# A change to a kernel

A Trainium2 kernel in raw Bass. Each change is traced through the code before it is run; then its result is given, and at the end why.

## The inputs

From the reference program:

~~~python
kernel_name = 'mk_gnn_preln_d4_gnn_r16_dd00a3'
~~~

The reference program's inputs, by name, type and shape:

~~~text
x: float32 [3125, 160]
src: int32 [100000]
dst: int32 [100000]
edge_attr_16: float32 [100000, 16]
edge_attr_3: float32 [100000, 3]
edge_attr_4: float32 [100000, 4]
edge_attr_64: float32 [100000, 64]
edge_attr_8: float32 [100000, 8]
node_vec1: float32 [3125, 1]
L0_gnn_W_skip0: float32 [64, 96]
L0_gnn_W_skip1: float32 [32, 32]
L0_gnn_W_nl0: float32 [64, 64]
L0_gnn_W_nl1: float32 [32, 32]
L0_gnn_W_fc1: float32 [64, 64]
L0_gnn_W_fc2: float32 [64, 224]
L0_gnn_W_out_s: float32 [96, 96]
L0_gnn_W_out_v: float32 [128, 32]
L1_gnn_W_sc_s: float32 [64, 64]
L1_gnn_W_sc_v: float32 [32, 32]
L1_gnn_W1_s: float32 [64, 64]
L1_gnn_W1_v: float32 [32, 32]
L1_gnn_W2_s: float32 [96, 64]
L1_gnn_W2_v: float32 [96, 32]
L1_gnn_W3: float32 [96, 1]
L1_gnn_fcW1: float32 [8, 64]
L1_gnn_fcW2: float32 [64, 192]
L2_gnn_Wfc1: float32 [16, 64]
L2_gnn_Wfc2: float32 [64, 192]
L2_gnn_Wsc0: float32 [64, 64]
L2_gnn_Wsc1: float32 [32, 32]
L2_gnn_Wl1_0: float32 [64, 64]
L2_gnn_Wl1_1: float32 [32, 32]
L2_gnn_Wl2_s: float32 [96, 64]
L2_gnn_Wl2_v: float32 [96, 32]
L2_gnn_Wa: float32 [96, 1]
L3_gnn_gamma_s: float32 [64]
L3_gnn_beta_s: float32 [64]
L3_gnn_gamma_v: float32 [32]
L3_gnn_Ws_src: float32 [64, 64]
L3_gnn_Wv_src: float32 [32, 32]
L3_gnn_Ws_dst: float32 [64, 64]
L3_gnn_Wv_dst: float32 [32, 32]
L3_gnn_W_rbf: float32 [16, 224]
L3_gnn_W_alpha: float32 [96, 64]
L3_gnn_alpha_dot: float32 [1, 4, 16]
L3_gnn_Ws_val: float32 [96, 64]
L3_gnn_Wv_val: float32 [128, 32]
L3_gnn_Wg: float32 [64, 32]
L3_gnn_w2_ss: float32 [64]
L3_gnn_w2_sv: float32 [64]
L3_gnn_w2_vs: float32 [32]
L3_gnn_w2_vv0: float32 [32]
L3_gnn_w2_vv1: float32 [32]
L3_gnn_Ws_vlin: float32 [96, 64]
L3_gnn_Wv_vlin: float32 [128, 32]
L3_gnn_Wps: float32 [64, 64]
L3_gnn_Wpv: float32 [32, 32]
~~~

## The kernel

This version passes the check below. Parts that the changes do not touch are left out, as marked.

~~~python
import itertools
import math
from contextlib import ExitStack
import concourse.bass as bass
from concourse import mybir
ALU = mybir.AluOpType
ACT = mybir.ActivationFunctionType
AX = mybir.AxisListType.X
F32 = mybir.dt.float32
I32 = mybir.dt.int32
I16 = mybir.dt.int16
P = 128
NODES, DIM = 3125, 160
SLOTS = 25
# ... lines 15 to 17 left out
TILES = 784
GROUP = 4
GROUPS = TILES // GROUP
QT, QK = 112, 7
UNITS = TILES // 2
WINDOWS = SLOTS
HALF = 13
HALVES = ((0, HALF), (HALF, SLOTS))
MORE = WINDOWS - 1
# ... lines 27 to 32 stand in the diff
AHEAD = 5
ZERO_AT = 18432 - 480
SP_WEIGHTS = 32
RUN_BANKS = (2, 3, 3, 3)
TURN_BANKS = (0, 1, 4, 5)
# ... lines 38 to 41 left out
SPEC = {
    0: dict(k=64, w=224, f=480, vec=128, table=160, out_s=96, skip=192),
    1: dict(k=8, w=192, f=384, vec=96, table=160, out_s=64, skip=160),
    2: dict(k=16, w=192, f=385, vec=96, table=160, out_s=64, skip=160),
    3: dict(k=16, w=224, f=164, vec=32, table=160, out_s=64, skip=160),
# ... lines 47 to 50 left out
    def step(self):
        self.n += 1
        return 1
# ... lines 54 to 62 left out
def unrolled(count, stages):
    ahead, behind = min(lag for lag, _ in stages), max(lag for lag, _ in stages)
    for i in range(ahead, count + behind):
        for lag, stage in stages:
            if 0 <= i - lag < count:
                stage(i - lag)
def among_first(g, n):
    return isinstance(g, int) and g < n
def build(nc, a, out, layers=(0, 1, 2, 3)):
    with ExitStack() as ctx:
# ... lines 73 to 89 left out
        aux = sb("aux", [P, ALL_TILES, 5])
        src_i = sb("src_i", [P, ALL_TILES], I32)
        dst_i = sb("dst_i", [P, TILES], I32)
        src_f = sb("src_f", [P, ALL_TILES])
        in_window = sb("in_window", [P, ALL_TILES])
        window_i = sb("window_i", [P, UNITS], I32)
        unit_i = sb("unit_i", [P, MORE], I32)
# ... lines 97 to 100 left out
        ident = sb("ident", [P, P])
        lower = sb("lower", [P, P])
        spare = sb("spare", [P, 1])
        lane = sb("lane", [P, 1])
# ... lines 105 to 128 left out
        wt = {}
# ... lines 130 to 137 left out
        weight("rbf", 48, 224)
        for l in range(4):
            weight(f"in_s{l}", 64, 160 if l == 0 else 128)
            weight(f"in_v{l}", 96, 192)
        weight("out_s0", 96, 96)
        weight("out_v0", 128, 32)
        for l in (1, 2):
            weight(f"out_s{l}", 96, 64)
            weight(f"out_v{l}", 96, 32)
            weight(f"out_a{l}", 96, 1)
# ... lines 148 to 161 left out
        w2 = sb("w2", [P, 3])
        phase = sem("phase")
        dve_own, act_own, pool_own = sem("dve_own"), sem("act_own"), sem("pool_own")
        loaded, zero_made, zeroed = sem("loaded"), sem("zero_made"), sem("zeroed")
# ... lines 166 to 172 stand in the diff
            "attr_in0", "attr_in1", "key_in0", "hid_mm", "hid_out", "fc_mm", "fc_out", "keys_read", "turned_keys",
            "rows_mm", "edges_done", "run_mm", "run_out", "weights_scaled",
            "scalars_in0", "scalars_in1", "hidden_mm", "hidden_out", "weights_mm", "rows_out", "messages_done",
            "sums_mm", "sums_added", "acc_zeroed", "acc_whole", "acc_turned", "acc_in_sbuf", "acc_mm", "acc_out",
# ... lines 177 to 187 left out
        s = type("Signals", (), one)
# ... lines 189 to 278 left out
        B = border_views()
# ... lines 280 to 309 left out
        def setup_views():
# ... lines 311 to 313 left out
            v.firstI = g(UNITS, dt=I32)
            v.window, v.one, v.is_lower = g(UNITS), g(UNITS), g(UNITS)
            v.j, v.n2, v.r = g(TILES), g(TILES), g(TILES)
            v.e3 = g(TILES * 3)
            v.e4 = g(TILES * 4)
            v.dst = g(TILES)
# ... lines 320 to 326 stand in the diff
            assert g.used() <= ZERO_AT
            v.zero = work[:, ZERO_AT:ZERO_AT + 480]
            return v
        U = setup_views()
        def group_rows(d):
            return d.rearrange("(g p t) f -> g p (t f)", t=GROUP, p=P)
        def arrived(g, n):
            return 16 * min(g // n + 1, GROUPS // n) + 32 * max(0, (g - GROUPS) // n + 1)
# ... lines 335 to 353 left out
        def _(sp):
            n = 0
            def load(dst, src):
                nonlocal n
                sp.dma_start(dst, src).then_inc(loaded, 16)
                n += 16
            sp.dma_start(x[:], a["x"].rearrange("(j p) c -> p j c", p=P)).then_inc(s.x_in, 16)
# ... lines 361 to 371 left out
            sp.wait_ge(s.blocks_zeroed, 1)
            for l, (_, _, f_v, k_v) in enumerate(INPUT_MAPS):
                for i in range(3):
                    for k, key in enumerate((f_v, k_v)):
                        c0 = 96 * k + V * i
# ... lines 377 to 383 left out
            for table in src_sum:
                sp.dma_start(table.rearrange("(p r) f -> p r f", p=P),
                             U.zero.unsqueeze(1).broadcast_to([P, TABLE_ROWS // P, 480])).then_inc(zeroed, 16)
# ... lines 387 to 394 left out
            def table_out(l):
                tables = ((node_table[l], fore[:, 0:SLOTS * DIM].rearrange("p (j c) -> p j c", j=SLOTS)),) if l < 3 else \
                    ((src_table[0:ROWS], fore[:, 0:SLOTS * DIM].rearrange("p (j c) -> p j c", j=SLOTS)), (dst_table, skip[:, :, 0:DIM]))
                for j0, j1 in HALVES:
                    sp.wait_ge(s.h_out, l * SLOTS + j1)
                    for table, rows in tables:
                        sp.dma_start(table.rearrange("(j p) c -> p j c", p=P)[:, j0:j1, :], rows[:, j0:j1, :]).then_inc(s.table_done, 16)
                sp.wait_ge(s.table_done, (32, 64, 128)[l - 1])
            attrs64 = a["edge_attr_64"]
            def edge_scalars(g):
# ... lines 405 to 410 left out
                else:
                    for i in range(2):
                        unit = more[2 * (g - GROUPS) + i]
# ... lines 414 to 416 left out
            def edge_keys(g):
# ... lines 418 to 424 left out
                else:
                    for i in range(2):
                        unit = more[2 * (g - GROUPS) + i]
# ... lines 428 to 430 left out
            def scalars(l):
                attrs, k = a[("", "edge_attr_8", "edge_attr_16")[l]], SPEC[l]["k"]
                at = (l - 1) * ALL_GROUPS
                def stage(g):
# ... lines 435 to 440 left out
                    else:
                        for i in range(2):
                            unit = more[2 * (g - GROUPS) + i]
# ... lines 444 to 463 left out
            if 3 in layers:
                table_out(3)
                barrier(sp, "sp")
                def rbf(g):
# ... lines 468 to 489 left out
                sp.wait_ge(s.border_rows, 16 * MORE)
                sp.dma_start(src_table[ROWS:ROWS + MORE * P].rearrange("(k p) c -> p k c", p=P), T.border).then_inc(s.border_kept, 16)
                unrolled(GROUPS, [(0, lambda g: rbf(g) if g >= 2 else None), (-2, lambda g: dst_keys(g) if g >= 2 else None), (5, keep_h)])
                sp.wait_ge(s.h_kept0, 16 * (GROUPS // 2))
                sp.wait_ge(s.h_kept1, 16 * (GROUPS // 2))
# ... lines 495 to 500 left out
                def load_h(g):
# ... lines 502 to 508 left out
                    else:
                        for i in range(2):
                            unit = more[2 * (g - GROUPS) + i]
# ... lines 512 to 514 left out
                unrolled(ALL_GROUPS, [(0, load_h)])
# ... lines 516 to 525 left out
        def _(pool):
# ... lines 527 to 529 left out
            last_src_row = pool.to_reg(ROWS + MORE * P - 1)
            def gather(dst, table, idx, bound):
                return pool.indirect_dma_start(dst, None, table, bass.IndirectOffsetOnAxis(ap=idx, axis=0),
                                               bounds_check=bound, oob_is_err=True)
            nc.gpsimd.memset(U.zero, 0.0).then_inc(pool_own, own.step())
            nc.gpsimd.memset(ident[:], 0.0).then_inc(pool_own, own.step())
            nc.gpsimd.memset(lower[:], 1.0).then_inc(pool_own, own.step())
            nc.gpsimd.iota(U.columnI, pattern=[[1, P]], base=0, channel_multiplier=0).then_inc(pool_own, own.step())
            nc.gpsimd.iota(U.trashI, pattern=[[0, 2]], base=ROWS, channel_multiplier=1).then_inc(pool_own, own.step())
            pool.wait_ge(pool_own, own.n)
            nc.gpsimd.affine_select(out=ident[:], in_=ident[:], compare_op=ALU.not_equal, fill=1.0, base=0,
                                        pattern=[[-1, P]], channel_multiplier=1).then_inc(pool_own, own.step())
            nc.gpsimd.affine_select(out=lower[:], in_=lower[:], compare_op=ALU.is_gt, fill=0.0, base=0,
                                        pattern=[[-1, P]], channel_multiplier=1).then_inc(pool_own, own.step())
# ... lines 544 to 549 stand in the diff
                        pool.wait_ge(s.messages_done, (l - 1) * ALL_GROUPS + g - DEPTH + 1)
                    for t in range(GROUP):
                        e = g * GROUP + t
                        gather(W.got[:, g % DEPTH, t, :], node_table[l], src_i[:, e:e + 1], last_row).then_inc(
                            got[l][g % DEPTH], 16)
                return stage
            def scatter(g):
                for t in range(GROUP):
# ... lines 558 to 560 left out
                    pool.wait_ge(s.run_out, e + 1)
                    pool.indirect_dma_start(
                        src_sum[t], bass.IndirectOffsetOnAxis(ap=put_i[:, e:e + 1], axis=0),
# ... lines 564 to 567 left out
            unrolled(ALL_GROUPS, [(0, scatter)])
            barrier(pool, "pool")
            for l in (1, 2):
# ... lines 571 to 573 left out
                unrolled(ALL_GROUPS, [(0, gathers_by_src(l))])
                barrier(pool, "pool")
            if 3 in layers:
# ... lines 577 to 579 left out
                pool.wait_ge(s.border_src_in, 16 * MORE)
# ... lines 581 to 599 left out
        def _(act):
# ... lines 601 to 606 left out
            def function(t, v, of, by=1.0):
                asked["functions"] += 1
                act.wait_ge(s.function_asked, asked["functions"])
                act.activation(t, v, of, scale=by).then_inc(s.function_done, 1)
# ... lines 611 to 646 left out
            act.sem_inc(s.weights_ready, 2)
# ... lines 648 to 650 left out
            def features(l):
                at = l * SLOTS
                def stage(j):
# ... lines 654 to 657 left out
                    if l < 3:
                        act.activation(Nv.h[:, b, 0:S], x[:, j, 0:S], ACT.Relu, bias=stats[:, 1, j:j + 1], scale=stats[:, 0, j:j + 1])
                        act.activation(Nv.h[:, b, S:DIM].rearrange("p (i m) -> p m i", i=3),
                                       x[:, j, S:DIM].rearrange("p (m i) -> p m i", i=3), ACT.Relu,
                                       bias=stats[:, 1, j:j + 1], scale=stats[:, 0, j:j + 1]).then_inc(s.h_ready, 1)
                    else:
                        act.activation(Nv.h[:, b, :], fore[:, j * DIM:(j + 1) * DIM], ACT.Copy).then_inc(s.h_ready, 1)
                return stage
            def features_turned(l):
                at = l * SLOTS
                def stage(j):
# ... lines 669 to 673 left out
                    if l < 3:
                        act.activation(Nv.hT[0:64, buffer, 0, :], scalars, ACT.Copy)
                        act.activation(Nv.hT[0:96, buffer, 1, :], vectors, ACT.Copy).then_inc(s.h_in_sbuf, 1)
                    else:
                        act.activation(Nv.hT[0:64, buffer, 0, :], scalars, ACT.Identity, bias=beta_s[:], scale=gamma_s[:])
                        act.activation(Nv.hT[0:96, buffer, 1, :], vectors, ACT.Copy, scale=gamma_v[:]).then_inc(s.h_in_sbuf, 1)
# ... lines 680 to 685 left out
            def relu_out(g):
# ... lines 687 to 691 left out
            def fc_out(g):
# ... lines 693 to 695 left out
                for i in range(2):
                    act.wait_ge(s.fc_mm, 2 * g + i + 1)
                    act.activation(E.w[:, b, 2 * i:2 * i + 2, :].rearrange("p t c -> p (t c)"), bank[:, 1, 0:448], ACT.Copy).then_inc(s.fc_out, 1)
            def run_out(g):
                b, f = g % 2, SPEC[0]["f"]
                for t in range(GROUP):
# ... lines 702 to 705 left out
                    act.activation(E.run[:, b, t * f:(t + 1) * f], bank[:, 6 + n % 2, 0:f], ACT.Copy).then_inc(s.run_out, 1)
            def hidden_out(l):
                at = (l - 1) * ALL_GROUPS
                def stage(g):
# ... lines 710 to 713 left out
                    act.activation(W.hid[0:64, b, :], bank[0:64, 0, :], ACT.Silu,
                                   scale=(8 ** -0.5, 0.25)[l - 1]).then_inc(s.hidden_out, 1)
# ... lines 716 to 728 left out
            def sums_turned(l):
                at = l * SLOTS
                vec, top = SPEC[l]["vec"], 64 if l == 3 else 96
                def stage(j):
# ... lines 733 to 737 left out
                    act.activation(Nv.hT[0:vec, buffer, 1:4, :], bank[0:vec, turn, 128:512].rearrange("p (i n) -> p i n", i=3),
                                   ACT.Copy).then_inc(s.acc_in_sbuf, 1)
                return stage
            def sums_out(l):
                conv = conv_view(l)
                def stage(j):
                    place = post_places(l, j)[1]
                    act.wait_ge(s.acc_mm, l * SLOTS + j + 1)
                    by = {1: attr, 2: rcnt}[l][:, j:j + 1] if l in (1, 2) else 1.0
                    act.activation(conv[:, j, :], bank[:, place, 0:OUT_WIDTH[l]], ACT.Copy, scale=by).then_inc(s.acc_out, 1)
# ... lines 748 to 797 left out
            def root_among(j):
                if j == 9:
                    root(U.j, U.n2)
            unrolled(SLOTS, [(-1, features(0)), (0, root_among), (0, features_turned(0))])
            act.wait_ge(s.gate_weights_mm, 1)
            act.activation(wt["val_s"][:, 0:32], bank[0:96, 0, 0:32], ACT.Copy).then_inc(act_own, own.step())
# ... lines 804 to 810 stand in the diff
            after_first()
            for l in (1, 2):
                barrier(act, "act")
                unrolled(ALL_GROUPS, [(-1, rows_by_y0(l)), (-3, hidden_out(l))])
                barrier(act, "act")
                if l == 1:
                    after_second()
            if 3 in layers:
# ... lines 819 to 821 left out
                def m1_turned(h):
                    act.wait_ge(s.m1_turned, h + 1)
                    act.activation(T.t1[:, h % 2], bank[:, 2:4, 0:384], ACT.Copy).then_inc(s.m1_in_sbuf, 1)
                def weights_by_y0_3(h):
                    b, at = h // 2 % 2, h % 2 * 2
                    act.wait_ge(s.w3_mm, h + 1)
                    for t in range(2):
                        act.activation(T.w[:, b, at + t, 0:96], bank[:, t, 0:96], ACT.Copy,
                                       scale=y[:, h * 2 + t:h * 2 + t + 1, 0])
                    act.activation(T.w[:, b, at:at + 2, 96:224], bank[:, 0:2, 96:224], ACT.Copy).then_inc(s.w3_out, 1)
                def dst_rows_out(h):
# ... lines 833 to 836 left out
                    act.activation(T.rows[:, g % AHEAD, at:at + 2, :].rearrange("p t c -> p (t c)"), dst_rows_mm(),
                                   ACT.Copy).then_inc(s.gd_out, 1)
                def turns(h):
                    if h % 2 == 0:
# ... lines 841 to 844 left out
                        act.activation(T.turns[:, g % 3].rearrange("p t (r i) -> p t r i", r=3), windows_of_y, ACT.Copy).then_inc(s.turns_out, 1)
                def values_out(h):
# ... lines 847 to 850 left out
                    act.activation(T.cv[:, b, at:at + 2], c1[:, :, 96:292], ACT.Copy).then_inc(s.values_read, 1)
                def by_y0(h):
                    b, at = h // 2 % 2, h % 2 * 2
                    act.wait_ge(s.sigmoid_out, h + 1)
                    for t in range(2):
                        last = act.activation(T.f2[:, b, at + t, 0:64], T.f2[:, b, at + t, 96:160], ACT.Copy,
                                              scale=y[:, h * 2 + t:h * 2 + t + 1, 0])
                    last.then_inc(s.values_out, 1)
                def m2_turned(h):
                    act.wait_ge(s.m2_turned, h + 1)
                    act.activation(T.t2[:, h % 2], bank[:, 2:4, 0:384], ACT.Copy).then_inc(s.m2_in_sbuf, 1)
                def linear_out(h):
# ... lines 863 to 868 left out
                    act.activation(T.c2[:, b, at:at + 2], c2[:, :, 64:192], ACT.Copy).then_inc(s.linear_out, 1)
# ... lines 870 to 872 left out
                for k in range(QK):
                    act.wait_ge(s.scores_turned, 1)
                    act.sem_inc(s.scores_turned, -1)
                    act.activation(C.aT[0:QT, k], bank[0:QT, k % 2, :].rearrange("p (h n) -> p h n", h=4), ACT.Copy).then_inc(s.scores_in_sbuf, 1)
                act.wait_ge(s.scores_shifted, 1)
                act.sem_inc(s.scores_shifted, -1)
                act.activation(aux[:, 0:TILES, 0:4], aux[:, 0:TILES, 0:4], ACT.Exp).then_inc(act_own, own.step())
# ... lines 880 to 882 left out
                def spread(g):
# ... lines 884 to 889 left out
                    act.activation(P2.spread[:, b].rearrange("p t (h c) -> p t h c", h=4),
                                   weights.unsqueeze(3).broadcast_to([P, GROUP, 4, 8]), ACT.Copy).then_inc(s.p2_spread, 1)
                def places(g):
# ... lines 893 to 895 left out
                    act.activation(P2.msg[:, b, :, 160:164], aux[:, g * GROUP:(g + 1) * GROUP, 0:4], ACT.Copy)
                    for t in (2, 3):
                        e = g * GROUP + t
                        act.activation(P2.away[:, b, t - 2, :], column[:], ACT.Abs, bias=in_window[:, e:e + 1], scale=-1.0).then_inc(act_own, own.step())
                    act.wait_ge(act_own, own.n)
                    act.activation(P2.sel[:, b, 2:4], P2.away[:, b], ACT.Relu, bias=unity[:], scale=-1.0).then_inc(s.p2_places, 1)
                unrolled(ALL_GROUPS, [(-1, spread), (0, places)])
# ... lines 903 to 908 left out
        def _(pe):
            def features_turns(l):
                def stage(j):
# ... lines 912 to 915 left out
                    for i, (c0, w) in enumerate([(0, 64), (64, 96)]):
                        last = nc.tensor.transpose(bank[0:w, turn, i * P:(i + 1) * P], Nv.h[:, j % 4, c0:c0 + w], ident[:])
                    last.then_inc(s.h_turned, 1)
                return stage
            def features_products(l):
                def stage(j):
                    _, place, buffer, deep = prep_places(l, j)
                    pe.wait_ge(s.h_in_sbuf, l * SLOTS + j + 1)
# ... lines 924 to 929 stand in the diff
                        both = o[:, 0:320].rearrange("p (a c) -> p a c", a=2)
                        to_s, to_v = both[:, :, 0:S], both[:, :, S:DIM]
                    nc.tensor.matmul(to_s, Nv.hT[0:64, buffer, 0, :], wt[f"in_s{l}"][:], start=True, stop=True)
                    nc.tensor.matmul(to_v, Nv.hT[0:96, buffer, 1, :], wt[f"in_v{l}"][:], start=True, stop=True).then_inc(s.h_mm, 1)
                return stage
            warmed = itertools.count(1)
            def products_on_x(count):
                for _ in range(count):
                    nc.tensor.matmul(bank[:, OUT_BANKS[3], 0:480], ident[:], x[:, 0:3, :].rearrange("p j c -> p (j c)"),
# ... lines 939 to 942 left out
            def prep(l):
# ... lines 944 to 946 left out
                unrolled(HALF, [(0, turns), (2, products)])
                pe.wait_ge(s.h_out, l * SLOTS + HALF)
                warm()
                unrolled(SLOTS - HALF, [(0, lambda i: turns(HALF + i)), (2, lambda i: products(HALF + i))])
# ... lines 951 to 956 left out
            def edge_weights(i):
                def stage(g):
                    b = g % 2
                    pe.wait_ge(s.hid_out, g + 1)
                    if g or i:
                        pe.wait_ge(s.fc_out, 2 * g + i)
                    for t in range(2):
                        at = (2 * i + t) * P
                        last = nc.tensor.matmul(bank[:, 1, t * 224:(t + 1) * 224], E.hid[0:64, b, at:at + P], wt["fc2_0"][:],
                                                start=True, stop=True)
                    last.then_inc(s.fc_mm, 1)
                return stage
            table = fore[:, 0:SLOTS * DIM].rearrange("p (j c) -> p j c", c=DIM)
            held = [pe.alloc_register(f"pe_held{i}") for i in range(16)]
            def window_rows(u):
# ... lines 972 to 976 left out
                window = pe.snap(held[u % 16], min_val=0, max_val=WINDOWS - 1)
# ... lines 978 to 988 left out
            def sums(g):
                b, f = g % 2, SPEC[0]["f"]
                pe.wait_ge(s.edges_done, g + 1)
                for t in range(GROUP):
                    n = g * GROUP + t
                    if n >= 2:
                        pe.wait_ge(s.run_out, n - 1)
# ... lines 996 to 1052 left out
            def sums_products(l):
                vec, out_s = SPEC[l]["vec"], SPEC[l]["out_s"]
# ... lines 1055 to 1079 left out
            pe.wait_ge(s.weights_ready, 2)
            unrolled(SLOTS, [(0, features_turns(0)), (2, features_products(0))])
            nc.tensor.matmul(bank[0:96, 0, 0:32], val_sT[:], wt["gate"][:], start=True, stop=True).then_inc(s.gate_weights_mm, 1)
# ... lines 1083 to 1093 left out
            if 3 in layers:
# ... lines 1095 to 1121 left out
                def dst_rows(h):
# ... lines 1123 to 1130 left out
                    for t in range(2):
                        window = pe.snap(held[(2 * h + t) % 16], min_val=0, max_val=WINDOWS - 1)
# ... lines 1133 to 1221 left out
        def _(dve):
# ... lines 1223 to 1254 left out
            for l in range(4):
                V_.memset(wt[f"in_v{l}"][:], 0.0).then_inc(dve_own, c.step())
# ... lines 1257 to 1260 left out
            dve.sem_inc(s.blocks_zeroed, 1)
            dve.wait_ge(zero_made, 2)
            V_.tensor_copy(column[:], U.columnI).then_inc(dve_own, c.step())
            V_.tensor_copy(spare[:], U.trashI[:, 0:1]).then_inc(dve_own, c.step())
            V_.memset(U.one, 1.0).then_inc(dve_own, c.step())
            V_.memset(unity[:], 1.0).then_inc(dve_own, c.step())
            dve.wait_ge(dve_own, c.n)
            V_.tensor_scalar(U.lane, spare[:], 1.0, -float(ROWS), ALU.mult, ALU.add).then_inc(dve_own, c.step())
            V_.tensor_scalar(lane[:], spare[:], 1.0, -float(ROWS), ALU.mult, ALU.add).then_inc(dve_own, c.step())
# ... lines 1270 to 1293 left out
            def norm(l, j0, j1, among=None):
# ... lines 1295 to 1301 left out
                if l == 3:
# ... lines 1303 to 1325 left out
                    inverse_root(stats[:, 4, j0:j1], V, 1e-5, stats[:, 8, j0:j1], stats[:, 9, j0:j1])
                    for i in range(3):
                        tt(nv[:, :, V * i:V * (i + 1)], hv[:, :, i:3 * V:3], bc(stats[:, 4, j0:j1], 2, V), ALU.mult).then_inc(dve_own, c.step())
                        dve.wait_ge(dve_own, c.n)
                dve.wait_ge(dve_own, c.n)
                dve.sem_inc(s.normed, 1)
            def rows_out(l):
                def stage(j):
                    dve.wait_ge(s.h_mm, l * SLOTS + j + 1)
# ... lines 1335 to 1340 stand in the diff
                        V_.tensor_copy(skip[:, j, 96:192], o[:, 256:352]).then_inc(s.h_out, 1)
                    elif l < 3:
                        V_.tensor_scalar(row, o[:, 0:DIM], attr[:, j:j + 1], None, ALU.mult)
                        V_.tensor_scalar(skip[:, j, 0:DIM], o[:, DIM:2 * DIM], attr[:, j:j + 1], None, ALU.mult).then_inc(s.h_out, 1)
                    else:
                        V_.tensor_copy(row, o[:, 0:DIM])
                        V_.tensor_copy(skip[:, j, 0:DIM], o[:, DIM:2 * DIM]).then_inc(s.h_out, 1)
                return stage
            dve.wait_ge(s.x_in, 16)
# ... lines 1350 to 1352 left out
            def rows_to_sbuf(count):
                for j in itertools.islice(mapped, count):
                    out_0(j)
            dve.wait_ge(loaded, LOADS)
            V_.tensor_copy(U.narrow[0:QT], U.wide[0:QT]).then_inc(s.keys_narrowed, 1)
            V_.tensor_copy(U.narrow_dst[0:QT], U.wide_dst[0:QT]).then_inc(s.keys_narrowed, 1)
            V_.tensor_copy(src_f[:, 0:TILES], src_i[:, 0:TILES]).then_inc(dve_own, c.step())
            V_.tensor_copy(U.dst, dst_i[:]).then_inc(dve_own, c.step())
            rows_to_sbuf(1)
            e4 = U.e4.rearrange("p (t c) -> p t c", c=4)
            V_.tensor_copy(y[:, 0:TILES, 0:4], e4).then_inc(dve_own, c.step())
            rows_to_sbuf(1)
            V_.tensor_copy(y[:, 0:TILES, 4:6], e4[:, :, 1:3]).then_inc(dve_own, c.step())
            rows_to_sbuf(1)
            V_.tensor_scalar(window_i[:], U.firstI, 7, 31, ALU.logical_shift_right, ALU.bitwise_and).then_inc(dve_own, c.step())
            dve.wait_ge(dve_own, c.n)
            e3 = U.e3.rearrange("p (t i) -> p t i", i=3)
# ... lines 1370 to 1376 stand in the diff
            inverse_root(U.n2, 3.0, 0.0, U.j, U.r)
            rows_to_sbuf(3)
            tt(aux[:, 0:TILES, 0:3], e3, bc(U.n2, 2, 3), ALU.mult).then_inc(dve_own, c.step())
            rows_to_sbuf(2)
            dve.wait_ge(dve_own, c.n)
            V_.tensor_copy(aux[:, 0:TILES, 3:5], aux[:, 0:TILES, 0:2]).then_inc(dve_own, c.step())
            rows_to_sbuf(1)
            def by_unit(table):
# ... lines 1385 to 1396 stand in the diff
            V_.scalar_tensor_tensor(U.shift, column[:, 1:1 + MORE], -float(P), U.none, ALU.mult, ALU.add).then_inc(dve_own, c.step())
            dve.wait_ge(dve_own, c.n)
            V_.tensor_copy(unit_i[:], U.before).then_inc(dve_own, c.step())
            V_.tensor_scalar(place[:, 0:UNITS], U.window, float(P), None, ALU.mult).then_inc(dve_own, c.step())
            V_.tensor_scalar(place[:, UNITS:UNITS + MORE], U.shift, -1.0, None, ALU.mult).then_inc(dve_own, c.step())
            dve.wait_ge(dve_own, c.n)
            V_.tensor_scalar(place[:], place[:], U.lane, None, ALU.add).then_inc(dve_own, c.step())
            dve.wait_ge(dve_own, c.n)
            held = [dve.alloc_register(f"dve_held{i}") for i in range(32)]
            def hold(values, most):
                dve.load(held[0:values.shape[1]], values)
# ... lines 1408 to 1423 stand in the diff
            dve.wait_ge(s.weights_ready, 1)
            def scale(name, by, c0=0, c1=None):
                w = wt[name]
# ... lines 1427 to 1448 stand in the diff
            tt(U.j[0:96, 0:64], wt["val_s"][:, 96:160], alpha_dot[0:96], ALU.mult).then_inc(dve_own, c.step())
            dve.wait_ge(dve_own, c.n)
            V_.tensor_reduce(wt["val_s"][:, 160:164], U.j[0:96, 0:64].rearrange("p (h c) -> p h c", h=4), AX, ALU.add).then_inc(dve_own, c.step())
            dve.wait_ge(dve_own, c.n)
            scale("val_s", 0.2, 160, 164)
# ... lines 1454 to 1461 left out
            def prep(l):
                for j0, j1 in HALVES:
                    norm(l, j0, j1)
                unrolled(SLOTS, [(0, rows_out(l))])
            def select(g, to):
                return tt(to, bc(in_window[:, g * GROUP:(g + 1) * GROUP], 2, P), bc(column[:], 1, GROUP), ALU.is_equal)
            def keys_by_place(g):
                b = g % 2
                dve.wait_ge(keys_in[g % DEPTH], arrived(g, DEPTH))
                if g >= 2:
                    dve.wait_ge(s.rows_mm, g - 1)
                for t in range(GROUP):
                    u = 2 * g + t // 2
# ... lines 1475 to 1480 stand in the diff
                if g >= 2:
                    dve.wait_ge(s.run_mm, GROUP * (g - 1))
                for t in range(GROUP):
                    V_.tensor_scalar(E.sel[:, b, t, :], keys[:, t, :], own_keys[:, t:t + 1], None, ALU.is_equal).then_inc(dve_own, c.step())
                for t in range(GROUP):
                    V_.scalar_tensor_tensor(E.first[:, t, :], keys[:, t, :], own_keys[:, t:t + 1],
                                            lower[:], ALU.is_equal, ALU.mult, accum_out=E.cnt[:, t:t + 1]).then_inc(
# ... lines 1488 to 1490 left out
                xs, xv = rows[:, :, 0:S], rows[:, :, S:DIM].rearrange("p t (i c) -> p t i c", c=V)
# ... lines 1492 to 1494 left out
                sh = aux[:, g * GROUP:(g + 1) * GROUP, :]
                def wv(c0):
                    return bc(w[:, :, c0:c0 + V], 2, 3)
                dve.wait_ge(s.rows_mm, g + 1)
                tt(t1, xv, bc(sh[:, :, 0:3], 3, V), ALU.mult).then_inc(dve_own, c.step())
                dotted = c.n
                dve.wait_ge(s.fc_out, 2 * g + 2)
# ... lines 1502 to 1504 left out
                V_.tensor_scalar(E.cnt, E.cnt, 1.0, None, ALU.is_lt).then_inc(dve_own, c.step())
                tt(u1[:, :, 0:2, :], xv[:, :, 1:3, :], bc(sh[:, :, 2:4], 3, V), ALU.mult).then_inc(dve_own, c.step())
# ... lines 1507 to 1509 left out
                tt(u1[:, :, 2:3, :], xv[:, :, 0:1, :], bc(sh[:, :, 4:5], 3, V), ALU.mult).then_inc(dve_own, c.step())
# ... lines 1511 to 1516 left out
                tt(u2[:, :, 0:1, :], xv[:, :, 2:3, :], bc(sh[:, :, 1:2], 3, V), ALU.mult).then_inc(dve_own, c.step())
# ... lines 1518 to 1520 left out
                tt(u2[:, :, 1:3, :], xv[:, :, 0:2, :], bc(sh[:, :, 2:4], 3, V), ALU.mult).then_inc(dve_own, c.step())
# ... lines 1522 to 1530 left out
            def window(l, u):
# ... lines 1532 to 1540 left out
            def border_tiles():
# ... lines 1542 to 1545 left out
                V_.memset(B.one, 1.0).then_inc(dve_own, c.step())
                yield
                done()
                V_.tensor_copy(B.window, tile_window_i[:]).then_inc(dve_own, c.step())
                yield
                done()
                V_.tensor_scalar(src_f[:, 0:TILES], B.window, float(P), lane[:], ALU.mult, ALU.add).then_inc(dve_own, c.step())
                yield
                for k in range(MORE):
                    done()
                    V_.scalar_tensor_tensor(B.lower, B.window, float(k + 1), B.one, ALU.is_lt, ALU.mult,
                                            accum_out=B.before[:, k:k + 1]).then_inc(dve_own, c.step())
                    yield
                done()
                V_.tensor_copy(B.src, src_i[:, 0:TILES]).then_inc(dve_own, c.step())
                V_.tensor_scalar(B.none, B.before, 0.5, 8192.0, ALU.is_lt, ALU.mult).then_inc(dve_own, c.step())
                yield
                done()
                V_.tensor_scalar(B.before, B.before, -1.0, 0.0, ALU.add, ALU.max).then_inc(dve_own, c.step())
                V_.scalar_tensor_tensor(B.shift, column[:, 1:1 + MORE], -float(P), B.none, ALU.mult, ALU.add).then_inc(dve_own, c.step())
                yield
                done()
                V_.tensor_copy(B.tile_i, B.before).then_inc(dve_own, c.step())
                V_.tensor_scalar(B.row, column[:, 0:MORE], float(P), lane[:], ALU.mult, ALU.add).then_inc(dve_own, c.step())
                yield
                done()
                V_.tensor_scalar(B.row, B.row, float(ROWS), None, ALU.add).then_inc(dve_own, c.step())
                for k in range(MORE):
# ... lines 1574 to 1577 left out
                    V_.tensor_copy(border_src_i[:, k:k + 1], src_i[:, bass.ds(at, 1)]).then_inc(dve_own, c.step())
                    V_.tensor_copy(border_dst_i[:, k:k + 1], dst_i[:, bass.ds(at, 1)]).then_inc(dve_own, c.step())
# ... lines 1580 to 1584 left out
                tt(B.dst, B.dst, B.shift, ALU.add).then_inc(dve_own, c.step())
# ... lines 1586 to 1590 left out
                V_.scalar_tensor_tensor(B.mask, B.dst, float(P), B.inside, ALU.is_lt, ALU.mult).then_inc(dve_own, c.step())
# ... lines 1592 to 1594 left out
                tt(B.row, B.row, B.mask, ALU.mult).then_inc(dve_own, c.step())
                yield
                for k in range(MORE):
# ... lines 1598 to 1602 left out
                    V_.tensor_scalar(here, here, B.rest[:, k:k + 1], B.row[:, k:k + 1], ALU.mult, ALU.add).then_inc(dve_own, c.step())
# ... lines 1604 to 1606 left out
            def edges_by_window(l):
                f, at = SPEC[l]["f"], (l - 1) * ALL_GROUPS
                def add(u):
                    if u == 0:
                        dve.wait_ge(s.acc_zeroed, l)
                    to = window(l, u)
                    dve.wait_ge(s.sums_mm, 2 * at + u + 1)
                    tt(to, to, bank[:, 5 + u % 3, 0:f], ALU.add).then_inc(s.sums_added, 1)
                def stage(g):
# ... lines 1616 to 1632 left out
                    tt(t1, xv, bc(yy[:, :, 1:4], 3, V), ALU.mult).then_inc(dve_own, c.step())
# ... lines 1634 to 1662 left out
                dve.wait_ge(s.sums_added, 2 * at + 2 * ALL_GROUPS - 2)
                add(2 * ALL_GROUPS - 2)
                dve.wait_ge(s.sums_added, 2 * at + 2 * ALL_GROUPS - 1)
# ... lines 1666 to 1668 left out
            def add_to_x(res, j0, j1):
                xs = x[:, j0:j1, :]
                tt(xs[:, :, 0:S], xs[:, :, 0:S], res[:, :, 0:S], ALU.add).then_inc(dve_own, c.step())
                for i in range(3):
                    tt(xs[:, :, S + i:DIM:3], xs[:, :, S + i:DIM:3], res[:, :, S + V * i:S + V * (i + 1)], ALU.add).then_inc(dve_own, c.step())
                dve.wait_ge(dve_own, c.n)
            def tail(l, j0, j1, among=None):
                dve.wait_ge(s.acc_out, l * SLOTS + j1)
                conv, res, kept = conv_view(l)[:, j0:j1, :], big[:, j0:j1, :], skip[:, j0:j1, :]
                if l == 0:
# ... lines 1679 to 1681 left out
                    for i in range(3):
                        tt(res[:, :, S + V * i:S + V * (i + 1)], conv[:, :, 96 + V * i:128 + V * i], kept[:, :, S:96], ALU.mult).then_inc(dve_own, c.step())
# ... lines 1684 to 1687 left out
                elif l == 1:
# ... lines 1689 to 1699 left out
                    for _ in range(2):
# ... lines 1701 to 1704 left out
                        V_.tensor_scalar(turns[:, 6:8, :], turns[:, 2:4, :], -0.5, None, ALU.is_lt).then_inc(dve_own, c.step())
# ... lines 1706 to 1754 left out
            def sums_whole(l):
# ... lines 1756 to 1762 left out
                if l == 3:
# ... lines 1764 to 1768 left out
                    for lo in range(0, 160, V):
                        part = acc[:, :, lo:lo + V].rearrange("p j (h c) -> p j h c", h=4)
                        tt(part, part, bc(Nv.rden, 3, 8), ALU.mult).then_inc(dve_own, c.step())
# ... lines 1772 to 1804 left out
            if 3 in layers:
# ... lines 1806 to 1809 left out
                def nine_products(v, g):
                    tt(nine.rearrange("p t (r i) c -> p t r i c", r=3), bc(v, 2, 3),
                       bc(T.turns[:, g % 3].rearrange("p t (r i) -> p t r i", r=3), 4, V), ALU.mult).then_inc(dve_own, c.step())
# ... lines 1813 to 1994 left out
                for k, taken in enumerate(hold(unit_i[0:1, 0:MORE], UNITS - 1)):
                    unit, to = taken(), TILES + 2 * k
# ... lines 1997 to 1999 left out
                def add3(u):
                    if u == 0:
                        dve.wait_ge(s.acc_zeroed, 3)
                    to = window(3, u)
# ... lines 2004 to 2095 left out
~~~

## The check

Each version is built for the chip and then run in the instruction-level simulator with its race detector on. The run must end, and the outputs must be finite and agree with the reference within bounds. A version can fail by a data race, a semaphore race, a deadlock, NaN or inf, wrong values, a read of memory that it has not written, or a refusal by the build. The simulator fills memory that was never written with NaN and refuses most reads of bytes that still belong to an earlier tile.

## Change 1, to the kernel above

~~~diff
--- before.py
+++ after.py
@@ -27,6 +27,7 @@
 ALL_TILES = TILES + 2 * MORE
 ALL_GROUPS = ALL_TILES // GROUP
 PAD_NODE = ROWS - 1
+COUNTED = 9
 S, V = 64, 32
 CHAINS = 4
 DEPTH = 4
@@ -166,7 +167,7 @@
         moved = sem("moved")
         weights_in = sem("weights_in")
         one = {n: sem(n) for n in (
-            "x_in", "blocks_zeroed", "weights_ready", "gate_weights_mm",
+            "counts_ready", "borders_copied", "weights_scaled_early", "x_in", "blocks_zeroed", "weights_ready", "gate_weights_mm",
             "keys_narrowed", "root_asked", "root_done", "table_in",
             "norm_ends", "normed", "h_ready", "h_turned", "h_in_sbuf", "h_mm", "h_out", "table_done", "sum_ready", "x_ready",
             "function_asked", "function_done",
@@ -320,7 +321,7 @@
             v.wide = g(QK, P, dt=I32)
             v.narrow = g(QK * P // 2).bitcast(I16).rearrange("p (k n) -> p k n", k=QK)
             v.columnI, v.trashI = g(P, dt=I32), g(2, dt=I32)
-            v.before, v.none, v.shift = g(MORE), g(MORE), g(MORE)
+            v.before, v.none, v.shift, v.by_lane, v.lower_units, v.next_lane = g(MORE), g(MORE), g(MORE), g(MORE), g(1), g(1)
             v.wide_dst = g(QK, P, dt=I32)
             v.narrow_dst = g(QK * P // 2).bitcast(I16).rearrange("p (k n) -> p k n", k=QK)
             v.lane = g(1)
@@ -544,6 +545,31 @@
             pool.wait_ge(pool_own, own.n)
             pool.sem_inc(pool_own, own.reset())
             pool.sem_inc(zero_made, 2)
+            def scale(w, by):
+                nc.gpsimd.tensor_scalar(w, w, by, None, ALU.mult).then_inc(s.weights_scaled_early, 1)
+                scale.n += 1
+            scale.n = 0
+            r3, r2 = 3 ** -0.5, 2 ** -0.5
+            pool.wait_ge(s.weights_ready, 1)
+            for l in (1, 2):
+                scale(wt[f"fc2_{l}"][:], 0.125)
+            scale(wt["fc2_0"][:, 160:192], r3)
+            scale(wt["fc2_0"][:, 192:224], r2)
+            for l in (1, 2):
+                scale(wt[f"in_s{l}"][:], 0.125)
+                scale(wt[f"in_v{l}"][:], 32 ** -0.5)
+                down = 96 ** -0.5 * (10 ** -0.5 if l == 1 else 1.0)
+                for w in ("out_s", "out_v"):
+                    scale(wt[f"{w}{l}"][:], down)
+                scale(wt[f"out_a{l}"][:], down * (0.1 if l == 1 else 1.0))
+            for row in (0, 32):
+                for by, c0 in ((r3, 160), (r2, 192)):
+                    pool.wait_ge(s.weights_scaled_early, scale.n)
+                    scale(wt["rbf"][row:row + 16, c0:c0 + V], by)
+            pool.wait_ge(s.weights_scaled_early, scale.n)
+            for l in (1, 2):
+                scale(wt[f"fc2_{l}"][:, 160:192], r3)
+            pool.wait_ge(s.weights_scaled_early, scale.n)
             def gathers_by_src(l):
                 def stage(g):
                     if g >= DEPTH:
@@ -804,7 +830,21 @@
             act.wait_ge(act_own, own.n)
             act.sem_inc(act_own, own.reset())
             barrier(act, "act")
-            unrolled(ALL_GROUPS, [(0, run_out), (-2, fc_out), (-3, relu_out)])
+            units = [act.alloc_register(f"act_unit{k}") for k in range(MORE)]
+            act.load(units, unit_i[0:1, 0:MORE])
+            def border_units(g):
+                k = g - 8
+                if not 0 <= k < MORE:
+                    return
+                unit, to = act.snap(units[k], min_val=0, max_val=UNITS - 1), TILES + 2 * k
+                for table in (src_i, src_f):
+                    act.activation(table[:, to:to + 2], table[:, 0:TILES].rearrange("p (u t) -> p u t", t=2)[:, bass.ds(unit, 1), :]
+                                   .rearrange("p o t -> p (o t)"), ACT.Copy).then_inc(s.borders_copied, 1)
+                for table in (y, aux):
+                    act.activation(table[:, to:to + 2, :].rearrange("p t c -> p (t c)"),
+                                   table[:, 0:TILES, :].rearrange("p (u t) c -> p u (t c)", t=2)[:, bass.ds(unit, 1), :]
+                                   .rearrange("p o c -> p (o c)"), ACT.Copy).then_inc(s.borders_copied, 1)
+            unrolled(ALL_GROUPS, [(0, run_out), (-2, fc_out), (-3, relu_out), (0, border_units)])
             for t in range(GROUP):
                 act.wait_ge(put[t], ALL_GROUPS * 16)
             barrier(act, "act")
@@ -924,6 +964,9 @@
                     if j >= deep:
                         pe.wait_ge(s.h_out, l * SLOTS + j - deep + 1)
                     o = bank[:, place, :]
+                    if l == 0 and j == COUNTED:
+                        pe.wait_ge(s.counts_ready, 1)
+                        nc.tensor.matmul(o[:, 400:400 + MORE], U.one[:, 0:P], U.by_lane, start=True, stop=True)
                     if l == 0:
                         to_s, to_v = o[:, 0:160], o[:, 160:352]
                     else:
@@ -1335,6 +1378,8 @@
                     o = bank[:, prep_places(l, j)[1], :]
                     row = fore[:, j * DIM:(j + 1) * DIM]
                     if l == 0:
+                        if j == COUNTED:
+                            V_.tensor_copy(U.before, o[:, 400:400 + MORE]).then_inc(dve_own, c.step())
                         V_.tensor_copy(row[:, 0:S], o[:, 0:64])
                         V_.tensor_copy(row[:, S:DIM], o[:, 160:256])
                         V_.tensor_copy(skip[:, j, 0:96], o[:, 64:160])
@@ -1370,7 +1415,12 @@
             tt(aux[:, 0:TILES, 0:3], e3, e3, ALU.mult).then_inc(dve_own, c.step())
             rows_to_sbuf(2)
             V_.tensor_copy(U.window, window_i[:]).then_inc(dve_own, c.step())
-            dve.wait_ge(dve_own, c.n)
+            V_.tensor_scalar(U.next_lane, U.lane, 1.0, None, ALU.add).then_inc(dve_own, c.step())
+            dve.wait_ge(dve_own, c.n)
+            V_.scalar_tensor_tensor(U.is_lower, U.window, U.next_lane, U.one, ALU.is_lt, ALU.mult,
+                                    accum_out=U.lower_units).then_inc(dve_own, c.step())
+            dve.wait_ge(dve_own, c.n)
+            V_.tensor_scalar(U.by_lane, ident[:, 0:MORE], U.lower_units, None, ALU.mult).then_inc(s.counts_ready, 1)
             V_.tensor_reduce(U.n2, aux[:, 0:TILES, 0:3], AX, ALU.add).then_inc(dve_own, c.step())
             rows_to_sbuf(2)
             dve.wait_ge(dve_own, c.n)
@@ -1385,12 +1435,8 @@
                 return table.rearrange("p (u t) -> p u t", t=2)
             V_.scalar_tensor_tensor(by_unit(in_window[:, 0:TILES]), bc(U.window, 2, 2), -float(P), by_unit(U.dst),
                                     ALU.mult, ALU.add).then_inc(dve_own, c.step())
-            for k in range(MORE):
-                V_.scalar_tensor_tensor(U.is_lower, U.window, float(k + 1), U.one, ALU.is_lt, ALU.mult,
-                                        accum_out=U.before[:, k:k + 1]).then_inc(dve_own, c.step())
-                if k % 2:
-                    rows_to_sbuf(1)
-                dve.wait_ge(dve_own, c.n)
+            rows_to_sbuf(SLOTS)
+            dve.wait_ge(dve_own, c.n)
             V_.tensor_scalar(U.none, U.before, 0.5, 8192.0, ALU.is_lt, ALU.mult).then_inc(dve_own, c.step())
             dve.wait_ge(dve_own, c.n)
             V_.tensor_scalar(U.before, U.before, -1.0, 0.0, ALU.add, ALU.max).then_inc(dve_own, c.step())
@@ -1408,16 +1454,6 @@
                 return [(lambda r=r: dve.snap(r, min_val=0, max_val=most)) for r in held[0:values.shape[1]]]
             for k, taken in enumerate(hold(unit_i[0:1, 0:MORE], UNITS - 1)):
                 unit, to = taken(), TILES + 2 * k
-                V_.tensor_copy(src_i[:, to:to + 2], by_unit(src_i[:, 0:TILES])[:, bass.ds(unit, 1), :]
-                               .rearrange("p o t -> p (o t)")).then_inc(dve_own, c.step())
-                V_.tensor_copy(y[:, to:to + 2, :].rearrange("p t c -> p (t c)"),
-                               y[:, 0:TILES, :].rearrange("p (u t) c -> p u (t c)", t=2)[:, bass.ds(unit, 1), :]
-                               .rearrange("p o c -> p (o c)")).then_inc(dve_own, c.step())
-                V_.tensor_copy(src_f[:, to:to + 2], by_unit(src_f[:, 0:TILES])[:, bass.ds(unit, 1), :]
-                               .rearrange("p o t -> p (o t)")).then_inc(dve_own, c.step())
-                V_.tensor_copy(aux[:, to:to + 2, :].rearrange("p t c -> p (t c)"),
-                               aux[:, 0:TILES, :].rearrange("p (u t) c -> p u (t c)", t=2)[:, bass.ds(unit, 1), :]
-                               .rearrange("p o c -> p (o c)")).then_inc(dve_own, c.step())
                 V_.tensor_scalar(in_window[:, to:to + 2], by_unit(U.dst)[:, bass.ds(unit, 1), :].rearrange("p o t -> p (o t)"),
                                  U.shift[:, k:k + 1], None, ALU.add).then_inc(dve_own, c.step())
             dve.wait_ge(dve_own, c.n)
@@ -1427,22 +1463,6 @@
                 V_.tensor_scalar(w[:, c0:c1 or w.shape[1]], w[:, c0:c1 or w.shape[1]], by, None, ALU.mult).then_inc(dve_own, c.step())
                 dve.wait_ge(dve_own, c.n)
             r3, r2 = 3 ** -0.5, 2 ** -0.5
-            scale("fc2_0", r3, 160, 192)
-            scale("fc2_0", r2, 192, 224)
-            for l in (1, 2):
-                scale(f"fc2_{l}", 0.125)
-                scale(f"fc2_{l}", r3, 160, 192)
-                scale(f"in_s{l}", 0.125)
-                scale(f"in_v{l}", 32 ** -0.5)
-                down = 96 ** -0.5 * (10 ** -0.5 if l == 1 else 1.0)
-                for w in ("out_s", "out_v"):
-                    scale(f"{w}{l}", down)
-                scale(f"out_a{l}", down * (0.1 if l == 1 else 1.0))
-            for row in (0, 32):
-                for by, c0 in ((r3, 160), (r2, 192)):
-                    part = wt["rbf"][row:row + 16, c0:c0 + V]
-                    V_.tensor_scalar(part, part, by, None, ALU.mult).then_inc(dve_own, c.step())
-            dve.wait_ge(dve_own, c.n)
             for at, rows, col, by in ((64, 32, 0, r3), (96, 32, 1, r2), (32, 32, 2, r2), (96, 32, 2, r2)):
                 V_.tensor_scalar(w2[at:at + rows, col:col + 1], w2[at:at + rows, col:col + 1], by, None, ALU.mult).then_inc(dve_own, c.step())
                 dve.wait_ge(dve_own, c.n)
@@ -1475,6 +1495,8 @@
                     last = V_.tensor_scalar(E.turned[:, b, t, :], E.keys[:, g % DEPTH, t, 1, :], place[:, u:u + 1], None, ALU.is_equal)
                 last.then_inc(s.turned_keys, 1)
             def edges(g):
+                if g == GROUPS:
+                    dve.wait_ge(s.borders_copied, 4 * MORE)
                 b = g % 2
                 keys = E.keys[:, g % DEPTH, :, 0, :]
                 own_keys = src_f[:, g * GROUP:(g + 1) * GROUP]
~~~

### Trace

**Step 1. The hunks in order.**
- `COUNTED = 9`: a constant.
- Three new semaphores: `counts_ready`, `borders_copied`, `weights_scaled_early`.
- `setup_views`: adds `by_lane` (24), `lower_units` (1), `next_lane` (1).
- Pool: scales of `fc2_*`, `in_*`, `out_*`, `rbf` after `weights_ready`.
- ACT: 24 registers from `unit_i`, and stage `border_units` copying `src_i`, `src_f`, `y`, `aux` into tiles 784 and up.
- PE: one matmul into `o[:, 400:424]` at layer 0, j = 9.
- DVE `rows_out`: copies these columns to `U.before`.
- DVE setup: `next_lane`, `lower_units`, `by_lane`.
- DVE: the 24-trip count loop goes; `rows_to_sbuf(SLOTS)` comes.
- DVE: four copies per border go, then the early scales go.
- DVE `edges`: at g = 196 a wait for `borders_copied` at 96.

**Step 2. Space in the setup views.** Sizes in floats: firstI and three others 4*392 = 1568; j, n2, r 2352; e3 2352; e4 3136; dst 784; wide and narrow 1344; columnI and trashI 130; the three old small ones 72; wide_dst and narrow_dst 1344; lane 1. This makes 13083, and 26 more give 13109, under `ZERO_AT` = 17952 by a wide margin. `assert g.used() <= ZERO_AT` holds. The total number of semaphores cannot be formed from the printed lines.

**Step 3. Is the count the same number?** Before, `before[:, k]` was the sum over units of (window < k+1). Now partition p holds `next_lane` = p+1 and `lower_units[p]` = the count of windows < p+1. `U.window` must be alike on all partitions. `place` = window*128 + lane, compared with keys on each partition, uses it that way, and `unit_i` is loaded from partition 0 alone. `by_lane[p,k] = ident[p,k]*lower_units[p]`. The matmul is ones.T @ by_lane, so out[m,k] = lower_units[k] for all 128 m. Counts are at most 392, and each sum has one nonzero term, so the value is exact. `U.one[:, 0:P]` lies within 392 columns.

**Step 4. Who writes the operands first?** `U.lane` was written in early setup; `next_lane` is followed by `dve.wait_ge(dve_own, c.n)`. `lower_units` is the accumulator output, followed by another wait. The Trainium skill's Vector engine page warns that a statistic used as the next op's scalar goes stale without a semaphore; both places have it. `ident` comes from Pool, and DVE passed `dve.wait_ge(zero_made, 2)`, which Pool raises after waiting for its own count. `U.one` is covered by DVE's own waits before `by_lane` raises `counts_ready`, on which PE waits.

**Step 5. Can PE and DVE block each other at j = 9?** DVE moves 1+1+1+2 = 5 rows (j = 0..4) before `counts_ready`. These need PE products 0..4, none of which waits on the new signal. PE at j = 9 issues the count matmul after it. DVE then moves 2 rows (5, 6), asks for the root, and moves 3 rows (7, 8, 9). ACT serves `root_among(9)` before its `features_turned(9)`; DVE needs only products up to 6 before that root is asked, so nothing circles. Row 9 reads `o[:, 400:424]`. Old drain total: 13 plus 12 odd k = 25. The new one is 13, and `islice` over `mapped` takes the rest even with 25 asked. All 25 end at the same spot.

**Step 6. The PSUM bank.** Columns 400 to 423 fit in 512 and are clear of 0:160 and 160:352. The bank is free after PE's `h_out` wait, printed above the matmul. All three matmuls carry start and stop, so clearing the bank's written bits breaks no sum. Matmuls complete in program order, so `h_mm` on the last covers the first. `U.before` is copied with a `dve_own` increment, and `dve.wait_ge(dve_own, c.n)` after the drain precedes `U.none`. That is closed. An fp32 read of PSUM by DVE is legal, with one PSUM input.

**Step 7. Pool scales.** Counts: 2 + 2 + 5*2 = 14. Then wait 14, scale 15; wait 15, 16; wait 16, 17; wait 17, 18; wait 18; then fc2_l[160:192] makes 20; wait 20. The second pass over `fc2_l` thus comes after the first, and in-place work stays in each core's own partitions. Every wait equals all increments issued so far from one engine, so no other increment can meet it early. Factors: fc2 0.125 and r3, in_s 0.125, in_v 32^-0.5, down, out_a, rbf rows 0..15 and 32..47: all match the removed lines. Is anything scaled twice? The DVE versions are removed; what remains in the printed lines, `val_s` and `w2`, is not in Pool's list.

**Step 8. Is Pool ordered after the loads and before the readers?** The start is `pool.wait_ge(s.weights_ready, 1)`, the value on which DVE's old scales waited too. DVE had also passed `loaded`. But PE reads `in_s0` and the block-filled `in_v0` on `weights_ready` alone, so that signal appears to cover the weights. The ACT lines which gather the loads (611-646) are left out. The first reader is PE `edge_weights` with `fc2_0`, in the phase after ACT's `barrier`. Pool's own barrier before scatter would stand in lines 564-567, left out. ACT has barriers before and after the layer-0 edges; Pool prints the one after. A matching count wants one in the hidden lines. PE's products of layer 0 before it use only the weights `in_*0`, `val_sT` and `gate`, which Pool leaves alone. Pool's wait cannot block: ACT needs `zero_made` work at most, and that is raised before.

**Step 9. ACT border copies.** k = g-8: g = 8 gives k = 0, to = 784; g = 20 gives k = 12, to = 808; g = 31 gives k = 23, to = 830, ending at 832 = `ALL_TILES`. Four increments each give 96 = `4 * MORE`. ACT reads unit k*'s two tiles; views match the removed ones. int32 through fp32 is exact for row numbers near 3200. Whether the builder takes int32 in an activation is not stated by the Trainium skill; ACT converts through fp32 internally, and the Copy function is in every table set. The registers number 24 against DVE's 32 allocated, so that size is in use elsewhere.

**Step 10. Readers of the copied tiles.** `src_f` and `aux` are read by DVE `edges(g)`; the first group touching tile 784 is g = 196, and the wait stands at the head of that function. `keys_by_place`, which may run ahead, reads `place` and keys only. `src_i` columns feed Pool gathers of layers 1 and 2, past barriers; `y` serves ACT's `rows_by_y0` and the DVE edges in later layers. `in_window` and `U.shift` stay on DVE. ACT writes columns 784 and up while DVE reads below: disjoint. ACT's sources are not written in layer 0. `unit_i` is written by DVE before the barrier that ACT passes ahead of `act.load`. DVE lines 1454-1461 are left out; a read of border tiles there would be the gap.

**Step 11. Deadlock on `borders_copied`.** ACT issues the last copy at trip 31, after `run_out(31)`; DVE waits only at 196. ACT's trips to 31 need DVE groups far below that. No cycle.

**Step 12. Weighing.** No printed line shows a fault. The riskiest new access is the read of `fc2_0` on PE after Pool's scales, resting on Pool's barrier among left-out lines; next is the DVE read of `src_f` at g = 196, closed by `dve.wait_ge(s.borders_copied, 4 * MORE)`. The forecast is a pass, with a race over weights as the main alternative.

Verdict before the run: it passes the check (chance of passing: 77 in 100).

### Result

The version passed the check. It also gave the right result on a Trainium2 chip.

## Why change 1 passed

A near version failed with a data race:

~~~text
RaceCondition: Serialization hazard (Pool instruction with Q7 core 2 reading SBUF partitions 32-47 then Pool instruction with Q7 core 0 reading SBUF partitions 32-47): the earlier instruction is Pool instruction #26 and engine Pool is only synchronized with Pool instructions through #12 when the current instruction issues; two Q7 cores both reading, or both writing, the same 16 SBUF partitions at the same time can corrupt data and hang the Pool engine (seen on trn2 hardware). Make the Pool engine wait for the earlier instruction's completion before it issues the current one.
Earlier instruction:
[cut]
~~~

From that version to this one:

~~~diff
--- before.py
+++ after.py
@@ -564,6 +564,7 @@
                 scale(wt[f"out_a{l}"][:], down * (0.1 if l == 1 else 1.0))
             for row in (0, 32):
-                scale(wt["rbf"][row:row + 16, 160:192], r3)
-                scale(wt["rbf"][row:row + 16, 192:224], r2)
+                for by, c0 in ((r3, 160), (r2, 192)):
+                    pool.wait_ge(s.weights_scaled_early, scale.n)
+                    scale(wt["rbf"][row:row + 16, c0:c0 + V], by)
             pool.wait_ge(s.weights_scaled_early, scale.n)
             for l in (1, 2):
~~~

The easiest place to break is Pool's scaling of `wt["rbf"][row:row + 16, c0:c0 + V]` at row 32. In a Pool compute instruction the Q7 cores are counted from the operand's start partition, so here core 0 works on partitions 32-47. An earlier scale that starts at partition 0 and spans more than 32 rows gives those partitions to core 2. Consecutive Pool instructions do not hold the cores to each other; the GPSIMD page says so.

The line that keeps it right is `pool.wait_ge(s.weights_scaled_early, scale.n)` inside the loop. It waits for 14 before the first row-0 scale and for 16 before the first row-32 scale, so every whole-weight scale has completed. The wait for 18 orders the later `fc2_{l}` scales behind core 0's work.

The near version differs only by lacking that inner wait. Its message names core 2 and then core 0, both reading partitions 32-47, which fits a whole-weight scale followed by the row-32 `rbf` scale. The exact pair is likely, since the message is cut. The rule about shared partitions comes from the message. The chip run confirms this version; no chip run of the near version is shown.

The trace in hindsight. The forecast was right, but the trace passed over the decisive hazard. Step 7 listed the deciding waits (14, 15, 16, 17, 18) without seeing what they do. Its words "in-place work stays in each core's own partitions" are false: at row 32, core 0 serves partitions 32-47, which core 2 serves in scales starting at partition 0. Step 12 therefore named the PE read of `fc2_0` as riskiest. Recounted and sound: 13109 floats in the printed views (lines 311-313 are left out), 25 drained rows, 14, 18 and 20 scales, 96 border copies, group 196. Step 8 rested on left-out lines for Pool's barrier and the load signal, step 10 on left-out lines 1454-1461. The result settles the doubt in step 9 about the int32 activation copy, and step 2's doubt about the number of semaphores.

To carry over. When elementwise work moves to Pool, write down for each instruction which Q7 core serves which 16 partitions, counted from the operand's start partition. Where two unsynchronized instructions give one block to different cores, look for a completion wait between them.
